# A change to a kernel

A Trainium2 kernel in raw Bass for eight cores. Each change is traced through the code before it is run; then its result is given, and at the end why.

## The inputs

From the reference program:

~~~python
kernel_name = 'mk_vit_tower_d4_tok_img256_r4_aff801'
~~~

The reference program's inputs, by name, type and shape, before any split over the cores:

~~~text
x: float32 [8, 64, 128, 64]
L0_tok_W: float32 [64, 1152]
L0_attn_Wq: float32 [64, 64]
L0_attn_bq: float32 [64]
L0_attn_Wk: float32 [64, 64]
L0_attn_bk: float32 [64]
L0_attn_Wv: float32 [64, 64]
L0_attn_bv: float32 [64]
L0_attn_Wo: float32 [64, 64]
L0_attn_bo: float32 [64]
L0_attn_shift_logits: float32 [4, 4]
L0_attn_alibi_slope: float32 [4]
L0_ffn_router_w: float32 [8, 64]
L0_ffn_w1: float32 [8, 64, 64]
L0_ffn_b1: float32 [8, 64]
L0_ffn_w2: float32 [8, 64, 64]
L0_ffn_b2: float32 [8, 64]
L1_attn_Wq: float32 [64, 64]
L1_attn_Wk: float32 [64, 64]
L1_attn_Wv: float32 [64, 64]
L1_attn_Wm: float32 [64, 64]
L1_attn_W1: float32 [128, 128]
L1_attn_W2: float32 [128, 64]
L1_attn_g1: float32 [64]
L1_attn_b1: float32 [64]
L1_attn_g2: float32 [64]
L1_attn_b2: float32 [64]
L1_ffn_Wg: float32 [8, 64]
L1_ffn_bg: float32 [8]
L1_ffn_W1: float32 [8, 256, 64]
L1_ffn_b1: float32 [8, 256]
L1_ffn_W2: float32 [8, 64, 256]
L1_ffn_b2: float32 [8, 64]
L2_attn_Wq: float32 [64, 64]
L2_attn_Wk: float32 [64, 64]
L2_ffn_Wg: float32 [64, 8]
L2_ffn_bg: float32 [8]
L2_ffn_W1: float32 [8, 64, 256]
L2_ffn_b1: float32 [8, 256]
L2_ffn_W2: float32 [8, 256, 64]
L2_ffn_b2: float32 [8, 64]
L3_attn_Wk: float32 [64, 64]
L3_attn_Wv: float32 [64, 64]
L3_attn_Wr: float32 [64, 64]
L3_attn_Wo: float32 [64, 64]
L3_attn_Wk_ffn: float32 [64, 256]
L3_attn_Wv_ffn: float32 [256, 64]
L3_attn_Wr_ffn: float32 [64, 64]
L3_attn_g1: float32 [64]
L3_attn_b1: float32 [64]
L3_attn_g2: float32 [64]
L3_attn_b2: float32 [64]
L3_attn_spatial_decay: float32 [64]
L3_attn_spatial_first: float32 [64]
L3_ffn_W1: float32 [64, 256]
L3_ffn_b1: float32 [256]
L3_ffn_Wg: float32 [256, 8]
L3_ffn_bg: float32 [8]
L3_ffn_Wd: float32 [8, 256, 64]
L3_ffn_bd: float32 [8, 64]
~~~

## The kernel

This version passes the check below. Parts that the changes do not touch are left out, as marked.

~~~python
import numpy as np
import concourse.bass as bass
from concourse import mybir
from contextlib import ExitStack
F32 = mybir.dt.float32
U32 = mybir.dt.uint32
FR = mybir.dt.float32r
ALU = mybir.AluOpType
ACT = mybir.ActivationFunctionType
AX = mybir.AxisListType.X
B = 1
CORES = 8
# ... lines 13 to 17 left out
L = V * NP
TT = L // 128
HALF = L // 2
# ... lines 21 to 23 left out
EPS = 1e-5
# ... lines 25 to 49 left out
    "moe3": [("w1", HID), ("b1", 2), ("wr", 2 * E), ("w2", 2 * E * C), ("b2", E * C), ("br", TT * E)],
}
def columns(image):
    at, out = 0, {}
    for name, n in IMAGES[image]:
        out[name] = (at, n)
        at += n
    return out, at
class Memory:
    def __init__(self, nc, ctx):
        self.nc, self.ctx, self.open = nc, ctx, []
        self.stored = nc.alloc_semaphore("stored")
        self.loaded = {n: nc.alloc_semaphore(f"loaded_{n}") for n in (*IMAGES, "ident", "iota", "pos")}
        self.h = self.sb("h", [128, B, TT, C])
        self.ident = self.sb("ident", [128, 128])
# ... lines 65 to 71 stand in the diff
        self.xn = self.sb("xn", [128, TT, C])
        self.xc = self.sb("xc", [128, TT, C])
        self.pick = self.sb("pick", [128, 4 * 128], FR)
        self.bs = self.sb("bs", [128, TT, 6])
        self.mv = self.sb("mv", [128, TT, 2])
        self.ve = self.sb("ve", [128, TT])
        self.rs = self.sb("rs", [128, TT])
        self.images = {n: self.sb(f"img_{n}", [128, columns(n)[1]]) for n in IMAGES}
        self.pairs = [ctx.enter_context(nc.psum_tensor(f"banks{k}", [128, 1024], F32)) for k in range(4)]
        self.bank = [self.pairs[k // 2][:, 512 * (k % 2):512 * (k % 2) + 512] for k in range(8)]
    def sb(self, name, shape, dt=F32):
        return self.ctx.enter_context(self.nc.sbuf_tensor(name, shape, dt))
def per_tile(stat, width=C):
    return stat.unsqueeze(2).to_broadcast([128, stat.shape[1], width])
def of_parity(t, r):
    return t[:, r::2]
def of_half(t, g):
# ... lines 89 to 96 stand in the diff
            wait_source(g)
        bs, mv, at = part(mem.bs, g), part(mem.mv, g), 6 * m + 3 * g
        for k in range(TT // 2):
            ins = nc.vector.bn_stats(bs[:, k, :], source(g)[:, k])
        ins.then_inc(steps, 1)
        dve.wait_ge(steps, at + 1)
        for k in range(TT // 2):
# ... lines 104 to 112 stand in the diff
        if doubled:
# ... lines 114 to 128 stand in the diff
def open_sems(nc, mem, stage, names):
    sems = {n: nc.alloc_semaphore(f"{stage}_{n}") for n in names}
    mem.open.extend(sems.values())
    return sems
def close_sems(nc, mem):
    nc.clear_and_free_semaphores(mem.open)
    nc.all_engine_barrier()
    mem.open = []
def input_ready(dve, before):
    def wait(g):
        if before:
            signal, *counts = before.kept
            dve.wait_ge(signal, counts[g])
    return wait
class Stage:
# ... lines 144 to 148 left out
def stage_tok(nc, mem, ctx, x, images):
    sb = lambda n, s: ctx.enter_context(nc.sbuf_tensor(n, s, F32))
# ... lines 151 to 153 left out
    S = open_sems(nc, mem, "tok", ("x_first", "x_second", "edge", "zeroed", "fold_psum", "folded",
# ... lines 155 to 171 left out
    def on_sync(sp):
        load(sp, "tok")
        load_x(sp, 0, (0, 5))
        load_x(sp, 0, (5, 9))
        load_x(sp, 0, (9, 13))
        load_x(sp, 0, (13, 16))
        load_edge(sp, 0)
        sp.dma_start(mem.ident[:], images["ident"]).then_inc(mem.loaded["ident"], 16)
        load(sp, "attn0")
        sp.dma_start(mem.pos[:], images["pos"]).then_inc(mem.loaded["pos"], 16)
        load(sp, "moe0")
        sp.dma_start(mem.iota[:].rearrange("p t e -> p (t e)"), images["iota"]).then_inc(mem.loaded["iota"], 16)
        for name in ("attn1", "moe1", "attn2", "moe2", "attn3", "moe3"):
            load(sp, name)
    def on_pool(pool):
# ... lines 187 to 192 stand in the diff
    def on_vector(dve):
        dve.wait_ge(S["fold_psum"], 2)
        to, part = fold_part(1)
        nc.vector.tensor_copy(to, part).then_inc(S["folded"], 1)
        attn0_setup_vector(nc, dve, mem)
        h = mem.h[:, 0].rearrange("p (s q r) c -> p s r q c", s=2, q=2)
        dve.wait_ge(S["turned"], 1)
        for s in range(2):
            nc.vector.tensor_copy(h[:, s], turned[:, 256 * s:256 * s + 256].rearrange("p (r q c) -> p r q c", r=2, q=2)
                                  ).then_inc(S["kept"], 1)
    def on_scalar(act):
        load_x(act, 1, (0, 5))
        load_x(act, 1, (5, 9))
        load_x(act, 1, (9, 13))
        load_x(act, 1, (13, 16))
        load_edge(act, 1)
        act.wait_ge(S["fold_psum"], 1)
        to, part = fold_part(0)
        nc.scalar.activation(to, part, ACT.Copy).then_inc(S["folded"], 1)
# ... lines 212 to 217 left out
    def on_tensor(pe):
# ... lines 219 to 226 left out
        pe.wait_ge(S["zeroed"], 1)
# ... lines 228 to 249 left out
def image_part(mem, stage, name, rows=slice(0, 128)):
# ... lines 251 to 253 left out
def turn_pairs(nc, pe, tokens, mem, S, banks):
    for k in range(TT // 2):
        if k % 2 == 0:
            pe.wait_ge(S["xn_ready"], k // 2 + 1)
# ... lines 258 to 282 left out
def gate_vector(nc, dve, mem, S, gate, scores, bias):
# ... lines 284 to 292 left out
    if bias is None:
        step(nc.vector.tensor_copy(by_parity, scores))
    else:
        step(nc.vector.tensor_tensor(by_parity, scores, bias.rearrange("p (r x) -> p r x", r=2), ALU.add))
# ... lines 297 to 324 left out
    else:
# ... lines 326 to 331 left out
        step(nc.vector.reciprocal(wtop[:, 0], dif[:]))
        own()
        nc.vector.tensor_tensor(cw[:], hot[:, 0], per_tile(wtop[:, 0], E), ALU.mult).then_inc(S["weights_ready"], 1)
def gate_scalar(nc, act, S, gate):
    act.wait_ge(S["picked"], 1)
    if gate.top2:
        nc.scalar.activation(gate.ex[:, :, 0], gate.dif[:], ACT.Tanh, scale=0.5).then_inc(S["exp_ready"], 1)
    else:
        nc.scalar.activation(gate.ex[:], gate.lg[:], ACT.Exp).then_inc(S["exp_ready"], 1)
# ... lines 341 to 372 left out
def stage_moe0(nc, mem, ctx, stage, before):
    PAIRS = E // 2
    sb = lambda n, s, d=F32: ctx.enter_context(nc.sbuf_tensor(f"{stage}_{n}", s, d))
    w = weights_of(mem, stage)
    b1, w2 = w("b1"), w("w2")
    xt = sb("xt", [128, HALF])
    hid = sb("hid", [128, PAIRS, L])
    cwt = sb("cwt", [128, L], FR)
    ot = sb("ot", [128, HALF])
    gate = Gate(sb, True)
    S = open_sems(nc, mem, stage, LN_SEMS + XT_SEMS + GATE_SEMS + (
        "hidden", "hid_ready", "cwt_zeroed", "cwt_psum", "cwt_ready", "spread_psum", "weighed", "ot_psum", "ot_ready", "out_psum",
        "h_plus_xn", "kept"))
    HB, SC, T = mem.pairs[0:2], mem.bank[4:6], mem.bank[6:8]
# ... lines 387 to 393 stand in the diff
    def on_vector(dve):
        dve.wait_ge(mem.loaded["iota"], 16)
        layernorm_vector(nc, dve, mem, 0, S, input_ready(dve, before))
        pairs_vector(nc, dve, S, T, xt)
        gate_vector(nc, dve, mem, S, gate, mem.pairs[2].rearrange("p (r x) -> p r x", r=2)[:, :, 0:TT // 2 * E], None)
        cwt_vector(nc, dve, S, cwt, T)
        for p in range(PAIRS):
            dve.wait_ge(S["hid_ready"], p + 1)
            dve.wait_ge(S["spread_psum"], p + 1)
            nc.vector.tensor_tensor(hid[:, p], hid[:, p], CB[p][:], ALU.mult).then_inc(S["weighed"], 1)
        dve.wait_ge(S["h_plus_xn"], 1)
        dve.wait_ge(S["out_psum"], 1)
        for g in range(2):
            half = of_half(mem.h[:, 0], g)
# ... lines 408 to 413 stand in the diff
            act.wait_ge(S["hidden"], p + 1)
            nc.scalar.activation(hid[:, p], HB[p % 2][:], ACT.Gelu, bias=b1[:, p:p + 1]).then_inc(S["hid_ready"], 1)
            if p == 0:
                gate_scalar(nc, act, S, gate)
        cwt_scalar(nc, act, S, cwt, T)
        act.wait_ge(S["ot_psum"], 1)
        nc.scalar.activation(ot[:], OT, ACT.Copy).then_inc(S["ot_ready"], 1)
    def on_tensor(pe):
        pe.wait_ge(mem.loaded[stage], 16)
        fill(nc, mem, mem.bank[0], 11)
        turn_pairs(nc, pe, mem.xn, mem, S, T)
        pe.wait_ge(S["xt_ready"], 2)
        score_pairs(nc, pe, S, xt, w("wr"), SC)
        for p in range(PAIRS):
# ... lines 428 to 452 left out
def stage_moe_wide(nc, mem, ctx, stage, before):
    PAIRS, CHUNKS, UNITS, AHEAD, RING = E // 2, 2 * E, E, 8, 10
    relu = stage == "moe1"
    sb = lambda n, s, d=F32: ctx.enter_context(nc.sbuf_tensor(f"{stage}_{n}", s, d))
    w = weights_of(mem, stage)
    b1, w2, b2 = w("b1"), w("w2"), w("b2")
    xt = sb("xt", [128, HALF])
    hid = sb("hid", [128, RING, L])
    cwt = sb("cwt", [128, L], FR)
    cwb = sb("cwb", [128, PAIRS, L])
    wy = sb("wy", [128, PAIRS, L])
    gate = Gate(sb, True)
    S = open_sems(nc, mem, stage, LN_SEMS + XT_SEMS + GATE_SEMS + (
        "hidden", "hid_ready", "cwt_zeroed", "cwt_psum", "cwt_ready", "spread_psum", "spread_ready", "half_experts", "experts", "weighed",
        "summed", "out_psum", "kept"))
    HB, SC, T = mem.pairs[0:2], mem.bank[4:6], mem.bank[6:8]
    CB = mem.pairs[3]
    Y = (mem.pairs[2], mem.pairs[2], mem.pairs[3], mem.pairs[2])
    OUT = mem.bank[0:2]
# ... lines 472 to 478 stand in the diff
        layernorm_vector(nc, dve, mem, 0, S, input_ready(dve, before))
        pairs_vector(nc, dve, S, T, xt)
        gate_vector(nc, dve, mem, S, gate, mem.pairs[2].rearrange("p (r x) -> p r x", r=2)[:, :, 0:TT // 2 * E], w("br"))
        cwt_vector(nc, dve, S, cwt, T)
        for p in range(PAIRS - 1):
            dve.wait_ge(S["experts"], p + 1)
            dve.wait_ge(S["spread_ready"], p + 1)
            nc.vector.scalar_tensor_tensor(wy[:, p], Y[p][:], b2[:, p:p + 1], cwb[:, p], ALU.add, ALU.mult
                                           ).then_inc(S["weighed"], 1)
            if p:
                dve.wait_ge(S["weighed"], p + 1)
                if p == 2:
                    dve.wait_ge(S["summed"], 1)
                nc.vector.tensor_tensor(wy[:, 0], wy[:, 0], wy[:, p], ALU.add).then_inc(S["summed"], 1)
        p = PAIRS - 1
        dve.wait_ge(S["spread_ready"], p + 1)
        for r in range(2):
            cols = slice(512 * r, 512 * r + 512)
            dve.wait_ge(S["experts"], p + 1 + r)
            nc.vector.scalar_tensor_tensor(wy[:, p, cols], Y[p][:, cols], b2[:, p:p + 1], cwb[:, p, cols], ALU.add, ALU.mult
                                           ).then_inc(S["weighed"], 1)
        for r in range(2):
            dve.wait_ge(S["out_psum"], r + 1)
            half = of_parity(mem.h[:, 0], r)
# ... lines 503 to 508 stand in the diff
            if n >= RING:
                u = (n - RING) // 2
                act.wait_ge(S["half_experts" if u % 2 == 0 else "experts"], u // 2 + 1)
            act.wait_ge(S["hidden"], n + 1)
            chunk = chunk_of(n)
            nc.scalar.activation(hid[:, n % RING], HB[n % 2][:], ACT.Relu if relu else ACT.Gelu,
                                 bias=b1[:, chunk:chunk + 1]).then_inc(S["hid_ready"], 1)
        def spread(p):
            act.wait_ge(S["spread_psum"], p + 1)
            nc.scalar.activation(cwb[:, p], CB[:], ACT.Copy).then_inc(S["spread_ready"], 1)
        for n in range(2):
            evict(n)
        gate_scalar(nc, act, S, gate)
        for n in range(2, AHEAD):
# ... lines 523 to 528 left out
    def on_tensor(pe):
        pe.wait_ge(mem.loaded[stage], 16)
        fill(nc, mem, mem.bank[4], 20 if relu else 11)
# ... lines 532 to 537 left out
        def unit(u):
            p, part = u // 2, u % 2
            if part == 0:
# ... lines 541 to 547 left out
            for r in range(2):
                for e in range(2):
                    at = C * (4 * p + 2 * e + part)
                    last = nc.tensor.matmul(Y[p][C * e:C * e + C, 512 * r:512 * r + 512], w2[:, at:at + C],
                                            hid[:, (2 * u + e) % RING, 512 * r:512 * r + 512],
                                            start=(part == 0), stop=(part == 1))
                if part == 1 and (r == 1 or p == PAIRS - 1):
                    last.then_inc(S["experts"], 1)
            if part == 0:
# ... lines 557 to 588 left out
def stage_moe3(nc, mem, ctx, stage, before):
    sb = lambda n, s, d=F32: ctx.enter_context(nc.sbuf_tensor(f"{stage}_{n}", s, d))
    w = weights_of(mem, stage)
    b1, wr, w2, b2d = w("b1"), w("wr"), w("w2"), w("b2", slice(0, TT * E))
    xt = sb("xt", [128, HALF])
    hid = sb("hid", [128, 2, L])
    cwt = sb("cwt", [TT * E, 128])
    prod = sb("prod", [128, 2, 512])
    parts = sb("parts", [128, 2, E, C])
    res = sb("res", [128, TT, C])
    gate = Gate(sb, False)
    S = open_sems(nc, mem, stage, LN_SEMS + XT_SEMS + GATE_SEMS + (
        "hidden", "hid_ready", "experts", "weighed", "summed", "parted", "folding", "folded", "cwt_psum", "cwt_ready", "bias_psum", "h_plus_bias", "kept"))
    HB, SC, T = mem.pairs[0:2], mem.bank[4], mem.bank[6:8]
    Y = (mem.bank[5], *mem.bank[0:4])
# ... lines 604 to 610 stand in the diff
            nc.gpsimd.tensor_tensor(part[:, 0:4], part[:, 0:4], part[:, 4:8], ALU.add).then_inc(S["folding"], 1)
            pool.wait_ge(S["folding"], 2 * n + 1)
            nc.gpsimd.tensor_tensor(part[:, 0:2], part[:, 0:2], part[:, 2:4], ALU.add).then_inc(S["folding"], 1)
            pool.wait_ge(S["folding"], 2 * n + 2)
            nc.gpsimd.tensor_tensor(res[:, j], part[:, 0], part[:, 1], ALU.add).then_inc(S["folded"], 1)
    def on_vector(dve):
        dve.wait_ge(mem.loaded[stage], 16)
        layernorm_vector(nc, dve, mem, 0, S, input_ready(dve, before))
        pairs_vector(nc, dve, S, T, xt)
        gate_vector(nc, dve, mem, S, gate, SC[:, 0:TT * E].rearrange("p (r x) -> p r x", r=2), w("br"))
        def add_bias():
            dve.wait_ge(S["bias_psum"], 1)
            nc.vector.tensor_tensor(mem.h[:, 0], mem.h[:, 0], BB.rearrange("p (t c) -> p t c", c=C), ALU.add
                                    ).then_inc(S["h_plus_bias"], 1)
        def weigh(n):
# ... lines 626 to 637 left out
        def keep(r):
            dve.wait_ge(S["summed"], 2 if r == 0 else 5)
            dve.wait_ge(S["folded"], 2 if r == 0 else 3)
            dve.wait_ge(S["h_plus_bias"], 1)
            half = of_parity(mem.h[:, 0], r)
            nc.vector.tensor_tensor(half, half, res[:, 4 * r:4 * r + 4], ALU.add).then_inc(S["kept"], 1)
        dve.wait_ge(S["weights_ready"], 1)
        weigh(0)
        weigh(1)
        total(0)
        weigh(2)
        total(1)
        add_bias()
        weigh(3)
        total(2)
        total(3)
        keep(0)
        weigh(4)
# ... lines 656 to 663 stand in the diff
            for c in range(2):
                act.wait_ge(S["hidden"], c + 1)
                nc.scalar.activation(hid[:, c, cols], HB[c][:, cols], ACT.Gelu, bias=b1[:, c:c + 1]
                                     ).then_inc(S["hid_ready"], 1)
        gate_scalar(nc, act, S, gate)
        act.wait_ge(S["cwt_psum"], 1)
        nc.scalar.activation(cwt[:], CT[0:TT * E, 0:128], ACT.Copy).then_inc(S["cwt_ready"], 1)
        for n, j in enumerate(BY_SCALAR):
            act.wait_ge(S["experts"], j + 1)
            if n >= 2:
                act.wait_ge(S["folded"], n - 1)
            for e in range(E):
                ins = nc.scalar.activation(parts[:, n % 2, e], Y[j % 5][:, C * e:C * e + C], ACT.Copy,
                                           scale=gate.cw[:, j, e:e + 1])
            ins.then_inc(S["parted"], 1)
# ... lines 679 to 719 left out
def stage_attn2(nc, mem, ctx, stage, before):
    sb = lambda n, s, d=F32: ctx.enter_context(nc.sbuf_tensor(f"{stage}_{n}", s, d))
# ... lines 722 to 725 left out
    top = sb("top", [128, TT])
    total = sb("total", [128, TT])
    inverse = sb("inverse", [128, TT])
    p = sb("p", [128, 2, L])
    pt = sb("pt", [128, 2, L])
    part = sb("part", [128, 2, 128])
    S = open_sems(nc, mem, stage, LN_SEMS + XT_SEMS + (
        "projected", "q_even", "q_odd", "k_ready", "scored", "topped", "exped", "p_turned", "pt_ready", "mixed",
        "part_ready", "gathered", "recip", "added"))
    TQ = mem.bank[0:2]
    SC = mem.pairs[1:3]
    PT = mem.bank[6:8]
    T = mem.bank[2:4]
    KB = mem.bank[4]
# ... lines 740 to 746 stand in the diff
        dve.wait_ge(S["projected"], 3)
        nc.vector.tensor_scalar(qs[:, cols(1)], TQ[1], C ** -0.5, None, ALU.mult).then_inc(S["q_odd"], 1)
        def maximum(u):
            dve.wait_ge(S["scored"], u + 1)
            nc.vector.tensor_reduce(top[:, u:u + 1], SC[u % 2][:], AX, ALU.max, negate=True).then_inc(S["topped"], 1)
        def copy_pt(u):
            dve.wait_ge(S["p_turned"], 2 * u + 2)
            nc.vector.tensor_copy(pt[:, u % 2, cols(1)], PT[1]).then_inc(S["pt_ready"], 1)
            nc.vector.reciprocal(inverse[:, u:u + 1], total[:, u:u + 1]).then_inc(S["recip"], 1)
        def finish(u):
            dve.wait_ge(S["gathered"], u + 1)
            dve.wait_ge(S["recip"], u + 1)
            nc.vector.scalar_tensor_tensor(mem.h[:, 0, u, :], TQ[u % 2][:, 128:128 + C], inverse[:, u:u + 1],
                                           mem.h[:, 0, u, :], ALU.mult, ALU.add).then_inc(S["added"], 1)
        for u in range(TT + 3):
            if u < TT:
                maximum(u)
            if 1 <= u <= TT:
                copy_pt(u - 1)
# ... lines 766 to 771 stand in the diff
        act.wait_ge(S["projected"], 2)
        nc.scalar.activation(qs[:, cols(0)], TQ[0], ACT.Copy, scale=C ** -0.5).then_inc(S["q_even"], 1)
        def exponentials(u):
            act.wait_ge(S["topped"], u + 1)
            if u >= 2:
                act.wait_ge(S["p_turned"], 2 * u - 2)
            nc.scalar.activation(p[:, u % 2, :], SC[u % 2][:], ACT.Exp, bias=top[:, u:u + 1],
                                 accum_out=total[:, u:u + 1]).then_inc(S["exped"], 1)
        def copy_pt(u):
            act.wait_ge(S["p_turned"], 2 * u + 1)
            nc.scalar.activation(pt[:, u % 2, cols(0)], PT[0], ACT.Copy).then_inc(S["pt_ready"], 1)
        def copy_part(u):
            act.wait_ge(S["mixed"], u + 1)
            if u >= 2:
                act.wait_ge(S["gathered"], u - 1)
            nc.scalar.activation(part[:, u % 2], TQ[u % 2][:, 0:128], ACT.Copy).then_inc(S["part_ready"], 1)
# ... lines 788 to 794 left out
    def on_tensor(pe):
# ... lines 796 to 834 left out
        def gather(u):
            pe.wait_ge(S["part_ready"], u + 1)
            nc.tensor.matmul(TQ[u % 2][:, 128:128 + C], part[:, u % 2], image_part(mem, "moe0", "fold"),
# ... lines 838 to 851 left out
def stage_attn1(nc, mem, ctx, stage, before):
    sb = lambda n, s, d=F32: ctx.enter_context(nc.sbuf_tensor(f"{stage}_{n}", s, d))
# ... lines 854 to 864 left out
    S = open_sems(nc, mem, stage, LN_SEMS + XT_SEMS + (
        "ones", "relu", "q_psum", "q_parts", "q_feat", "kv_psum", "k_parts", "k_feat", "v_ready", "kv_sum", "kvm_ready",
        "num_psum", "den_ready", "den_inverse", "num_ready", "msg_turned", "msgt_ready", "merged", "mg_turned",
        "mt_ready", "up", "up_ready", "down", "scaled", "h_plus_xn", "h_plus_bias", "kept"))
    T = mem.bank[0:2]
    Q = mem.bank[2]
    UP = mem.bank[2:4]
    KV = mem.bank[4:6]
    KS = mem.bank[6]
    MO = mem.bank[6:8]
    def cols(r):
        return slice(512 * r, 512 * r + 512)
    def four(bank, width):
        return bank[:, 0:4 * width].rearrange("p (k c) -> p k c", c=width)
    xn = mem.xn
# ... lines 880 to 893 stand in the diff
        pairs_vector(nc, dve, S, T, xt)
        for r in range(2):
            dve.wait_ge(S["k_parts"], r + 1)
            nc.vector.tensor_scalar(kr[:, r], four(KV[r], 2 * C)[:, :, 0:C], 0.0, None, ALU.max).then_inc(S["relu"], 1)
        for r in range(2):
            dve.wait_ge(S["relu"], r + 1)
            nc.vector.scalar_tensor_tensor(kf[:, r], ke[:, r], 1.0, kr[:, r], ALU.min, ALU.add
                                           ).then_inc(S["k_feat"], 1)
        dve.wait_ge(S["q_parts"], 1)
        nc.vector.scalar_tensor_tensor(qf[:], qe[:], 1.0, qr[:], ALU.min, ALU.add).then_inc(S["q_feat"], 1)
        head = w("head")
        dve.wait_ge(S["kv_sum"], 1)
        nc.vector.tensor_tensor(kvm[:, 0:C], KS[:, 0:C], head, ALU.mult)
        nc.vector.tensor_scalar(kvm[:, C:C + H1], head[:, 0:C:D1], KS[:, C:C + 1], None, ALU.mult
                                ).then_inc(S["kvm_ready"], 1)
        for r in range(2):
# ... lines 910 to 913 left out
            nc.vector.reciprocal(den[:, r], den[:, r]).then_inc(S["den_inverse"], 1)
            dve.wait_ge(S["den_inverse"], r + 1)
            nc.vector.tensor_tensor(of_parity(num, r).rearrange("p k (h d) -> p k h d", d=D1),
# ... lines 917 to 919 left out
        normalise(nc, dve, mem, lambda r: four(MO[r], C), lambda r: of_parity(mg, r), 1, S,
                  lambda r: dve.wait_ge(S["merged"], 1), of_parity)
        dve.wait_ge(S["mg_turned"], 2)
        nc.vector.tensor_scalar(mt[:, 256:512], T[1][:, 0:256], w("g1"), w("b1"), ALU.mult, ALU.add
                                ).then_inc(S["mt_ready"], 1)
        normalise(nc, dve, mem, lambda r: four(MO[r], C), lambda r: of_parity(mn, r), 2, S,
                  lambda r: dve.wait_ge(S["down"], r + 1), of_parity)
        dve.wait_ge(S["h_plus_bias"], 1)
        for r in range(2):
            part = of_parity(mn, r)
            dve.wait_ge(S["xn_ready"], 4 + r + 1)
            nc.vector.tensor_tensor(part, part, w("g2").unsqueeze(1).to_broadcast([128, TT // 2, C]), ALU.mult
                                    ).then_inc(S["scaled"], 1)
        dve.wait_ge(S["scaled"], 2)
        for g in range(2):
# ... lines 935 to 942 stand in the diff
            nc.scalar.activation(ke[:, r], four(KV[r], 2 * C)[:, :, 0:C], ACT.Exp).then_inc(S["k_parts"], 1)
        act.wait_ge(S["ones"], 1)
        for r in range(2):
            act.wait_ge(S["relu"], r + 1)
            nc.scalar.activation(vs[:, r, :, 0:C], four(KV[r], 2 * C)[:, :, C:2 * C], ACT.Copy).then_inc(S["v_ready"], 1)
        act.wait_ge(S["q_psum"], 1)
        nc.scalar.activation(qe[:], Q, ACT.Exp)
# ... lines 950 to 961 stand in the diff
        pe.wait_ge(mem.loaded[stage], 16)
        fill(nc, mem, UP[1], 6)
        turn_pairs(nc, pe, xn, mem, S, T)
        pe.wait_ge(S["xt_ready"], 2)
        for k in range(TT // 2):
            for r in range(2):
                last = nc.tensor.matmul(KV[r][:, 128 * k:128 * k + 128], xt[rows_of(r), tile(k)], w("wkv")[rows_of(r)],
                                        start=True, stop=True)
                if k == 3:
                    last.then_inc(S["kv_psum"], 1)
        for r in range(2):
            last = nc.tensor.matmul(Q[rows_of(r)], w("wq")[rows_of(r)], xt[rows_of(r)], start=True, stop=True)
        last.then_inc(S["q_psum"], 1)
        for r in range(2):
# ... lines 976 to 1005 left out
        pe.wait_ge(S["xn_ready"], 4)
# ... lines 1007 to 1022 left out
class Attn0:
    def __init__(self, mem, ctx):
        sb = lambda n, s, d=F32: ctx.enter_context(mem.nc.sbuf_tensor(f"attn0_{n}", s, d))
# ... lines 1026 to 1041 left out
        self.zeroed, self.steps, self.exped = (mem.nc.alloc_semaphore(f"early_{n}") for n in ("zeroed", "steps", "setup_exp"))
def attn0_zero(nc, pool, mem):
    own = mem.attn0
    zeroed = own.zeroed
    nc.gpsimd.memset(own.xp[:, 0:SMAX], 0.0).then_inc(zeroed, 1)
    nc.gpsimd.memset(own.xs[:], 0.0).then_inc(zeroed, 1)
    nc.gpsimd.memset(own.vw[:], 1.0).then_inc(zeroed, 1)
    nc.gpsimd.memset(own.qd[:], 0.0).then_inc(zeroed, 1)
    nc.gpsimd.memset(own.cn[:], 0.0).then_inc(zeroed, 1)
    pool.wait_ge(zeroed, 5)
    nc.gpsimd.memset(own.ctx_t[C:C + 1, :], 1.0).then_inc(zeroed, 1)
    for n, first in enumerate(SHIFTS):
        last = SHIFTS[n + 1] if n < 3 else L
        pool.wait_ge(zeroed, 6 + n)
        nc.gpsimd.memset(own.xs[C:C + 1, first:last], n + 1.0).then_inc(zeroed, 1)
    for n, (part, block_at) in enumerate(((64, NQ - 2), (32, NQ - 1), (64, NQ - 1))):
        pool.wait_ge(zeroed, 10 + n)
        nc.gpsimd.memset(own.vw[part:part + 32, block_at, C:C + 1], 0.0).then_inc(zeroed, 1)
    pool.wait_ge(zeroed, 13)
def attn0_setup_vector(nc, dve, mem):
    own = mem.attn0
# ... lines 1063 to 1072 left out
    nc.vector.reciprocal(own.srec[:], own.ssum[:]).then_inc(steps, 1)
# ... lines 1074 to 1080 left out
    nc.vector.reciprocal(own.wrec[:], own.ws[:, 0:1]).then_inc(steps, 1)
# ... lines 1082 to 1087 left out
def attn0_setup_scalar(nc, act, mem):
    own = mem.attn0
    act.wait_ge(own.steps, 3)
    nc.scalar.activation(own.setup[:, 0], image_part(mem, "attn0", "shift"), ACT.Exp, bias=own.smax[:]
                         ).then_inc(own.exped, 1)
    nc.scalar.activation(own.setup[:, 1], image_part(mem, "attn0", "svals"), ACT.Exp, scale=own.nslope[:]
                         ).then_inc(own.exped, 1)
def stage_attn0(nc, mem, ctx, stage, before):
    sb = lambda n, s, d=F32: ctx.enter_context(nc.sbuf_tensor(f"{stage}_{n}", s, d))
    w = weights_of(mem, stage)
    own = mem.attn0
# ... lines 1099 to 1109 left out
    S = open_sems(nc, mem, stage, LN_SEMS + (
# ... lines 1111 to 1116 left out
    PB = mem.bank[4:6]
    CB = mem.bank[6:8]
    VB = (CB[0], CB[1], TB[0], TB[1])
    NG = NQ // 4
    LAST = NG - 1
    def tokens_of(buffer, half):
        return buffer[:, SMAX:SMAX + L].rearrange("c (v s n) -> c s n v", s=2, n=8)[:, half]
    def by_patch(bank):
        return bank.rearrange("c (n v) -> c n v", n=8)
    def sums(n):
        return CB[n % 2][:, 0:4 * (C + 1)].rearrange("p (b c) -> p b c", c=C + 1)
    def head_rows(hd):
        return slice(QB * hd, QB * hd + QB)
    def quarter(bank, part):
        return bank[:, 256 * part:256 * part + 256].rearrange("c (b q) -> c b q", q=QB)
# ... lines 1132 to 1138 stand in the diff
        pool.wait_ge(S["far_ready"], 1)
        nc.gpsimd.tensor_tensor(xs[0:C, CUT:L], far[:, 8:8 + L - CUT], far[:, 0:L - CUT], ALU.add).then_inc(S["xs_far"], 1)
        def keep_window(n):
            pool.wait_ge(S["mixed"], n + 1)
            nc.gpsimd.tensor_tensor(p[:, n % 2], p[:, n % 2], w("keep").unsqueeze(1).to_broadcast([128, 4, KW]),
                                    ALU.mult).then_inc(S["in_window"], 1)
        def scale_selection(n):
            pool.wait_ge(S["rec_ready"], n + 1)
            if n >= 2:
                pool.wait_ge(S["ctx_psum"], n - 1)
            nc.gpsimd.tensor_tensor(sel[:, n % 2], w("selq").unsqueeze(1).to_broadcast([128, 4, QB]),
                                    per_tile(rec[:, n % 2], QB), ALU.mult).then_inc(S["sel_ready"], 1)
        for n in range(NG + 3):
            if n < LAST:
# ... lines 1153 to 1155 left out
    def on_vector(dve):
        normalise(nc, dve, mem, lambda g: of_half(mem.h[:, 0], g), lambda g: of_half(twice, g), 0, S,
                  input_ready(dve, before), doubled=True)
# ... lines 1159 to 1168 left out
        def queries(part):
            dve.wait_ge(S["q_psum"], 2)
            for hd in range(H0):
                rows = head_rows(hd)
                ins = nc.vector.tensor_scalar(qd[rows, 16 + 8 * part:24 + 8 * part, hd, :], quarter(TB[1], part)[rows],
# ... lines 1174 to 1192 left out
        def divide(n):
# ... lines 1194 to 1196 left out
            nc.vector.reciprocal(rec[:, n % 2], sums(n)[:, :, C]).then_inc(S["rec_ready"], 1)
# ... lines 1198 to 1200 left out
        for n in range(1, NG + 4):
            if n < NG:
                maximum(n)
            if n == 2:
                to, part = value_part(3)
                dve.wait_ge(S["v_psum"], 4)
                nc.vector.tensor_copy(to, part).then_inc(S["v_vector"], 1)
# ... lines 1208 to 1215 left out
                nc.vector.tensor_tensor(pt[:, LAST % 2].rearrange("p (g q) -> p g q", q=QB),
                                        PB[LAST % 2][0:KW].rearrange("p (g q) -> p g q", q=QB),
                                        w("keept")[0:KW].unsqueeze(1).to_broadcast([KW, 16, QB]), ALU.mult
                                        ).then_inc(S["pt_masked"], 1)
            if n - 4 >= LAST - 1:
                divide(n - 4)
        dve.wait_ge(S["rec_ready"], NG)
        dve.wait_ge(S["ctx_psum"], LAST - 1)
        for hd in range(H0 // 2, H0):
            rows, cols = head_rows(hd), slice(DH0 * hd, DH0 * hd + DH0)
            ins = nc.vector.tensor_copy(cn[rows, LAST % 2, :, cols], sums(LAST)[rows, :, cols])
        ins.then_inc(S["cn_second"], 1)
        dve.wait_ge(S["out_psum"], 1)
        for g in range(2):
            half = of_half(mem.h[:, 0], g)
# ... lines 1231 to 1236 stand in the diff
        nc.scalar.activation(kt[:, SMAX:SMAX + 512], PB[0], ACT.Identity, bias=w("bk")).then_inc(S["k_first"], 1)
        act.wait_ge(S["q_psum"], 1)
        for part in range(2):
            for hd in range(H0):
                rows = head_rows(hd)
                ins = nc.scalar.activation(qd[rows, 8 * part:8 * part + 8, hd, :], quarter(TB[0], part)[rows], ACT.Identity,
                                           bias=bq[rows, :], scale=DH0 ** -0.5)
            ins.then_inc(S["q_first"], 1)
        def values(m):
            to, part = value_part(m)
            act.wait_ge(S["v_psum"], m + 1)
            nc.scalar.activation(to, part, ACT.Copy).then_inc(S["v_scalar"], 1)
        def exponentials(n):
            act.wait_ge(S["topped"], n + 1)
            if n >= 2:
                act.wait_ge(S["mixed"], n - 1)
            for k in range(4):
                nc.scalar.activation(e[:, n % 2, k, :], SB[n % 2][:, SW * k:SW * k + SW], ACT.Exp,
                                     bias=top[:, n % 2, k:k + 1]).then_inc(S["exped"], 1)
# ... lines 1256 to 1288 left out
    def on_tensor(pe):
# ... lines 1290 to 1295 left out
        for half in range(2):
            pe.wait_ge(S["xn_ready"], half + 1)
# ... lines 1298 to 1410 left out
def stage_attn3(nc, mem, ctx, stage, before):
    first_half, second_half = slice(0, C), slice(C, 128)
    sb = lambda n, s: ctx.enter_context(nc.sbuf_tensor(f"{stage}_{n}", s, F32))
# ... lines 1414 to 1420 left out
        sb(n, [128, HALF]) for n in ("a1", "e1", "a2", "e2", "top", "ev", "num", "den", "sr"))
    sy = sb("sy", [128, HALF])
    h2 = sb("h2", [128, HALF])
    relu, kk = sb("relu", [128, 4, HALF]), sb("kk", [128, 2, L])
    th, gated = sb("th", [128, 2, TT // 2, C]), sb("gated", [128, TT, C])
    S = open_sems(nc, mem, stage, LN_SEMS + (
        "consts", "x0_var", "x0_rstd", "x0_ready", "turned", "ht_ready", "kvr", "wkv", "logs", "exps", "sr_ready",
        "sy_ready", "x1_psum", "x1_ready", "turned2", "h2_ready", "up", "relu_ready", "kk_ready", "gate_psum",
        "th_ready", "down", "h_plus_x1", "gated", "kept"))
    ZT = mem.bank[0:2]
    K, VALUE, R = mem.bank[2:5]
    X1 = mem.bank[0:2]
    GATE = mem.bank[0:2]
    DOWN = (mem.bank[2], mem.bank[3])
    ZT2 = mem.bank[2:4]
    UP = mem.bank[4:8]
    def in_halves(t, half, r):
        return t[C * half:C * half + C].rearrange("c (v m two) -> c two m v", m=8, two=2)[:, r]
    def bank_half(bank, half, rows):
        return bank_mv(bank[rows])[:, :, V // 2 * half:V // 2 * (half + 1)]
# ... lines 1441 to 1451 stand in the diff
        dve.wait_ge(mem.loaded[stage], 16)
        nc.vector.memset(o[first_half, 0:1], -1e38)
        nc.vector.memset(p[first_half, 0:1], 0.0)
        nc.vector.memset(q[first_half, 0:1], 0.0)
        nc.vector.tensor_scalar(wu[:, 0:1], w("decay"), 1.0 / L, None, ALU.mult)
        nc.vector.tensor_scalar(wu[:, 1:2], w("first"), 1.0 / L, None, ALU.mult).then_inc(S["consts"], 1)
# ... lines 1458 to 1464 stand in the diff
                                    w("b1")[first_half], ALU.mult, ALU.add).then_inc(S["ht_ready"], 1)
        dve.wait_ge(S["x0_rstd"], 1)
        nc.vector.tensor_tensor(x0[:], mem.xc[:], per_tile(rs0[:]), ALU.mult).then_inc(S["x0_ready"], 1)
        done = [0]
        def step(ins):
            done[0] += 1
            ins.then_inc(S["wkv"], 1)
            return done[0]
        before, after = slice(0, HALF), slice(1, HALF + 1)
        def scan(state, half, decay, add, first, op0, op1):
            rows = slice(C * half, C * half + C)
            return step(nc.vector.tensor_tensor_scan(state[rows, after], decay[rows], add[rows],
                                                     state[rows, 0:1] if half else first, op0, op1))
        def hand_on(state):
            return step(nc.vector.tensor_copy(state[second_half, 0:1], state[first_half, HALF:HALF + 1]))
# ... lines 1480 to 1519 left out
        d = step(nc.vector.reciprocal(den[:], den[:]))
# ... lines 1521 to 1532 left out
        for r in range(2):
            nc.vector.tensor_tensor(of_parity(x1, r), of_parity(x0, r), by_tile(X1[r][:, 0:256]), ALU.add
                                    ).then_inc(S["x1_ready"], 1)
        normalise(nc, dve, mem, lambda r: of_parity(x1, r), lambda r: of_parity(z, r), 1, S,
                  lambda r: dve.wait_ge(S["x1_ready"], r + 1), of_parity)
        dve.wait_ge(S["turned2"], 2)
        nc.vector.tensor_scalar(h2[:, 256:512], ZT2[1][:, 0:256], w("g2"), w("b2"), ALU.mult, ALU.add
                                ).then_inc(S["h2_ready"], 1)
        for c in range(2):
            for r in range(2):
                dve.wait_ge(S["relu_ready"], 2 * c + r + 1)
                nc.vector.tensor_tensor(kk[:, c, 512 * r:512 * r + 512], UP[2 * c + r], relu[:, 2 * c + r], ALU.mult
                                        ).then_inc(S["kk_ready"], 1)
        dve.wait_ge(S["h_plus_x1"], 1)
        for r in range(2):
            dve.wait_ge(S["th_ready"], r + 1)
            dve.wait_ge(S["down"], r + 1)
            nc.vector.scalar_tensor_tensor(of_parity(gated, r), th[:, r], 1.0, by_tile(DOWN[r][:, 0:256]),
                                           ALU.add, ALU.mult).then_inc(S["gated"], 1)
            dve.wait_ge(S["gated"], r + 1)
            h = of_parity(mem.h[:, 0], r)
# ... lines 1554 to 1559 stand in the diff
                                 bias=w("b1")[first_half], scale=w("g1")[first_half]).then_inc(S["ht_ready"], 1)
        for n, log in enumerate((a2, e2, a1, e1)):
            act.wait_ge(S["logs"], n + 1)
# ... lines 1563 to 1568 stand in the diff
        for n in range(4):
            act.wait_ge(S["up"], n + 1)
            nc.scalar.activation(relu[:, n], UP[n], ACT.Relu).then_inc(S["relu_ready"], 1)
        act.wait_ge(S["gate_psum"], 1)
        for r in range(2):
            nc.scalar.activation(th[:, r], by_tile(GATE[r][:, 0:256]), ACT.Tanh, scale=0.5).then_inc(S["th_ready"], 1)
    def on_tensor(pe):
        def columns_of(u):
            return slice(C * u, C * u + C)
        for r in range(2):
            if r == 0:
                fill(nc, mem, UP[3], 10)
            pe.wait_ge(S["xn_ready"], r + 1)
            for k in range(TT // 2):
                last = nc.tensor.transpose(ZT[r][0:C, 128 * k:128 * k + 128], z[:, 2 * k + r], mem.ident[:])
# ... lines 1584 to 1597 left out
        pe.wait_ge(S["xn_ready"], 4)
# ... lines 1599 to 1636 left out
        mem = Memory(nc, ctx)
# ... lines 1638 to 1815 left out
~~~

## The check

Each version is built for the chip and then run in the instruction-level simulator with its race detector on. The run must end, and the outputs must be finite and agree with the reference within bounds. A version can fail by a data race, a semaphore race, a deadlock, NaN or inf, wrong values, a read of memory that it has not written, or a refusal by the build. The simulator fills memory that was never written with NaN and refuses most reads of bytes that still belong to an earlier tile.

## Change 1, to the kernel above

~~~diff
--- before.py
+++ after.py
@@ -65,7 +65,8 @@
         self.halves = self.sb("halves", [128, TT])
         self.eps = self.sb("eps", [128, TT])
         self.carrier = self.sb("carrier", [128, 1])
-        self.spare = self.sb("spare", [128, 1])
+        self.spare, self.tables = self.sb("spare", [128, 32]), 0
+        self.eps_squared = self.sb("eps_squared", [128, 1])
         self.zeros = self.sb("zeros", [128, 256])
         self.iota = self.sb("iota", [128, TT, E])
         self.pos = self.sb("pos", [1, L])
@@ -89,8 +90,7 @@
     return t[:, 4 * g:4 * g + 4]
 def layernorm_vector(nc, dve, mem, m, sems, wait_source=None):
     normalise(nc, dve, mem, lambda g: of_half(mem.h[:, 0], g), lambda g: of_half(mem.xn, g), m, sems, wait_source)
-def normalise(nc, dve, mem, source, out, m, sems, wait_source=None, part=of_half,
-              variance=(EPS, None, ALU.add), doubled=False):
+def normalise(nc, dve, mem, source, out, m, sems, wait_source=None, part=of_half, doubled=False):
     steps = sems["ln_steps"]
     for g in range(2):
         if wait_source:
@@ -104,9 +104,10 @@
             ins = nc.vector.bn_aggr(mv[:, k, :], bs[:, k, :])
         ins.then_inc(steps, 1)
         dve.wait_ge(steps, at + 2)
-        nc.vector.tensor_scalar(part(mem.ve, g), mv[:, :, 1], *variance).then_inc(sems["stats_ready"], 1)
         nc.vector.tensor_tensor(part(mem.xc, g), source(g), per_tile(mv[:, :, 0]), ALU.subtract).then_inc(steps, 1)
     for g in range(2):
+        dve.wait_ge(sems["std_ready"], 2 * m + g + 1)
+        nc.vector.reciprocal(part(mem.rs, g), part(mem.ve, g)).then_inc(sems["rstd_ready"], 1)
         dve.wait_ge(steps, 6 * m + 3 * g + 3)
         dve.wait_ge(sems["rstd_ready"], 2 * m + g + 1)
         centred, scale = part(mem.xc, g), per_tile(part(mem.rs, g))
@@ -114,15 +115,18 @@
             centred = centred.unsqueeze(2).to_broadcast([128, TT // 2, 2, C])
             scale = part(mem.rs, g).unsqueeze(2).unsqueeze(3).to_broadcast([128, TT // 2, 2, C])
         nc.vector.tensor_tensor(out(g), centred, scale, ALU.mult).then_inc(sems["xn_ready"], 1)
-def layernorm_pool(nc, pool, mem, m, sems, part=of_half):
+def layernorm_scalar(nc, act, mem, m, sems, part=of_half, scale=1.0, eps=None):
+    table_of(nc, mem, ACT.Sqrt)
     for g in range(2):
-        pool.wait_ge(sems["stats_ready"], 2 * m + g + 1)
-        nc.gpsimd.tensor_tensor(part(mem.rs, g), part(mem.ve, g), part(mem.halves, g), ALU.pow).then_inc(sems["rstd_ready"], 1)
-LN_SEMS = ("ln_steps", "stats_ready", "rstd_ready", "xn_ready")
+        act.wait_ge(sems["ln_steps"], 6 * m + 3 * g + 2)
+        nc.scalar.activation(part(mem.ve, g), part(mem.mv, g)[:, :, 1], ACT.Sqrt, scale=scale,
+                             bias=mem.eps[:, 0:1] if eps is None else eps).then_inc(sems["std_ready"], 1)
+LN_SEMS = ("ln_steps", "std_ready", "rstd_ready", "xn_ready")
 def carry_wait(nc, mem):
     nc.vector.tensor_copy(mem.carrier[:], mem.eps[:, 0:1])
 def table_of(nc, mem, function):
-    nc.scalar.activation(mem.spare[:], mem.eps[:, 0:1], function)
+    nc.scalar.activation(mem.spare[:, mem.tables:mem.tables + 1], mem.eps[:, 0:1], function)
+    mem.tables += 1
 def fill(nc, mem, bank, n):
     for _ in range(n):
         nc.tensor.matmul(bank[:, 0:256], mem.zeros[:, 0:128], mem.zeros[:], start=True, stop=True)
@@ -187,6 +191,7 @@
         nc.gpsimd.memset(mem.zeros[:], 0.0).then_inc(S["zeroed"], 1)
         nc.gpsimd.memset(mem.halves[:], -0.5)
         nc.gpsimd.memset(mem.eps[:], EPS)
+        nc.gpsimd.memset(mem.eps_squared[:], EPS * EPS).then_inc(S["zeroed"], 1)
         attn0_zero(nc, pool, mem)
         pool.wait_ge(mem.loaded["moe0"], 16)
         nc.gpsimd.tensor_copy(mem.pick[:], image_part(mem, "moe0", "pick"))
@@ -387,7 +392,6 @@
     CB = (mem.pairs[2], mem.pairs[0], mem.pairs[1], mem.pairs[3])
     OT, OUT = mem.bank[4], mem.bank[5]
     def on_pool(pool):
-        layernorm_pool(nc, pool, mem, 0, S)
         nc.gpsimd.memset(cwt[:].bitcast(F32), 0.0).then_inc(S["cwt_zeroed"], 1)
         pool.wait_ge(S["xn_ready"], 2)
         nc.gpsimd.tensor_tensor(mem.h[:, 0, :, :], mem.h[:, 0, :, :], mem.xn[:], ALU.add).then_inc(S["h_plus_xn"], 1)
@@ -408,6 +412,8 @@
             nc.vector.tensor_tensor(half, half, OUT[:, 256 * g:256 * g + 256].rearrange("p (t c) -> p t c", c=C), ALU.add
                                     ).then_inc(S["kept"], 1)
     def on_scalar(act):
+        layernorm_scalar(nc, act, mem, 0, S)
+        table_of(nc, mem, ACT.Gelu)
         act.wait_ge(mem.loaded[stage], 16)
         pairs_scalar(nc, act, S, T, xt)
         for p in range(PAIRS):
@@ -472,7 +478,6 @@
     def chunk_of(n):
         return 4 * (n // 4) + 2 * (n % 2) + n // 2 % 2
     def on_pool(pool):
-        layernorm_pool(nc, pool, mem, 0, S)
         nc.gpsimd.memset(cwt[:].bitcast(F32), 0.0).then_inc(S["cwt_zeroed"], 1)
     def on_vector(dve):
         dve.wait_ge(mem.loaded[stage], 16)
@@ -503,6 +508,8 @@
             nc.vector.tensor_tensor(half, half, OUT[r][:, 0:256].rearrange("p (k c) -> p k c", c=C), ALU.add
                                     ).then_inc(S["kept"], 1)
     def on_scalar(act):
+        layernorm_scalar(nc, act, mem, 0, S)
+        table_of(nc, mem, ACT.Tanh if relu else ACT.Gelu)
         act.wait_ge(mem.loaded[stage], 16)
         pairs_scalar(nc, act, S, T, xt)
         def evict(n):
@@ -604,7 +611,6 @@
     CT, BB = mem.bank[6], mem.bank[7]
     BY_VECTOR, BY_SCALAR = (0, 2, 4, 6, 7), (1, 3, 5)
     def on_pool(pool):
-        layernorm_pool(nc, pool, mem, 0, S)
         for n, j in enumerate(BY_SCALAR):
             pool.wait_ge(S["parted"], n + 1)
             part = parts[:, n % 2]
@@ -656,8 +662,9 @@
         total(4)
         keep(1)
     def on_scalar(act):
+        layernorm_scalar(nc, act, mem, 0, S)
+        table_of(nc, mem, ACT.Gelu)
         act.wait_ge(mem.loaded[stage], 16)
-        table_of(nc, mem, ACT.Gelu)
         pairs_scalar(nc, act, S, T, xt)
         for r in range(2):
             cols = slice(512 * r, 512 * r + 512)
@@ -740,7 +747,7 @@
     def cols(half):
         return slice(512 * half, 512 * half + 512)
     def on_pool(pool):
-        layernorm_pool(nc, pool, mem, 0, S)
+        pass
     def on_vector(dve):
         layernorm_vector(nc, dve, mem, 0, S, input_ready(dve, before))
         pairs_vector(nc, dve, S, T, xt)
@@ -766,6 +773,8 @@
             if u >= 3:
                 finish(u - 3)
     def on_scalar(act):
+        layernorm_scalar(nc, act, mem, 0, S)
+        table_of(nc, mem, ACT.Exp)
         pairs_scalar(nc, act, S, T, xt)
         act.wait_ge(S["projected"], 1)
         nc.scalar.activation(ks[:], KB, ACT.Copy).then_inc(S["k_ready"], 1)
@@ -880,14 +889,11 @@
     def on_pool(pool):
         pool.wait_ge(mem.loaded[stage], 16)
         nc.gpsimd.memset(vs[:], 1.0).then_inc(S["ones"], 1)
-        layernorm_pool(nc, pool, mem, 0, S)
         pool.wait_ge(S["xn_ready"], 2)
         nc.gpsimd.tensor_tensor(mem.h[:, 0], mem.h[:, 0], xn[:], ALU.add).then_inc(S["h_plus_xn"], 1)
         pool.wait_ge(S["h_plus_xn"], 1)
         nc.gpsimd.tensor_tensor(mem.h[:, 0], mem.h[:, 0], w("b2").unsqueeze(1).to_broadcast([128, TT, C]), ALU.add
                                 ).then_inc(S["h_plus_bias"], 1)
-        layernorm_pool(nc, pool, mem, 1, S, of_parity)
-        layernorm_pool(nc, pool, mem, 2, S, of_parity)
     def on_vector(dve):
         dve.wait_ge(mem.loaded[stage], 16)
         layernorm_vector(nc, dve, mem, 0, S, input_ready(dve, before))
@@ -935,8 +941,9 @@
             h = of_half(mem.h[:, 0], g)
             nc.vector.tensor_tensor(h, h, of_half(mn, g), ALU.add).then_inc(S["kept"], 1)
     def on_scalar(act):
+        layernorm_scalar(nc, act, mem, 0, S)
+        table_of(nc, mem, ACT.Exp)
         act.wait_ge(mem.loaded[stage], 16)
-        table_of(nc, mem, ACT.Exp)
         pairs_scalar(nc, act, S, T, xt)
         for r in range(2):
             act.wait_ge(S["kv_psum"], r + 1)
@@ -950,12 +957,14 @@
         nc.scalar.activation(qr[:], Q, ACT.Relu).then_inc(S["q_parts"], 1)
         act.wait_ge(S["msg_turned"], 1)
         nc.scalar.activation(msgt[:], T[0], ACT.Copy).then_inc(S["msgt_ready"], 1)
+        layernorm_scalar(nc, act, mem, 1, S, of_parity)
         act.wait_ge(S["mg_turned"], 1)
         nc.scalar.activation(mt[:, 0:256], T[0][:, 0:256], ACT.Identity, bias=w("b1"), scale=w("g1")
                              ).then_inc(S["mt_ready"], 1)
         for r in range(2):
             act.wait_ge(S["up"], r + 1)
             nc.scalar.activation(up[:, cols(r)], UP[r], ACT.Relu).then_inc(S["up_ready"], 1)
+        layernorm_scalar(nc, act, mem, 2, S, of_parity)
     def on_tensor(pe):
         def tile(k):
             return slice(128 * k, 128 * k + 128)
@@ -1132,7 +1141,6 @@
     def value_part(m):
         return vw[:, 8 * m:8 * m + 8, 0:C], VB[m][0:KW, :].rearrange("p (b c) -> p b c", c=C)
     def on_pool(pool):
-        layernorm_pool(nc, pool, mem, 0, S)
         pool.wait_ge(S["xp_odd"], 1)
         pool.wait_ge(S["xp_even"], 1)
         nc.gpsimd.tensor_tensor(far[:], xp[0:C, CUT + 4:L + 12], xp[0:C, CUT:L + 8], ALU.add).then_inc(S["far_ready"], 1)
@@ -1231,6 +1239,9 @@
             nc.vector.tensor_tensor(half, half, SB[0][:, 256 * g:256 * g + 256].rearrange("p (t c) -> p t c", c=C), ALU.add
                                     ).then_inc(S["added"], 1)
     def on_scalar(act):
+        act.wait_ge(own.zeroed, 1)
+        layernorm_scalar(nc, act, mem, 0, S)
+        table_of(nc, mem, ACT.Exp)
         act.wait_ge(S["turned"], 1)
         nc.scalar.activation(tokens_of(xp, 0), by_patch(TB[0]), ACT.Copy).then_inc(S["xp_even"], 1)
         act.wait_ge(S["k_psum"], 1)
@@ -1441,11 +1452,11 @@
     def by_tile(bank):
         return bank.rearrange("p (t c) -> p t c", c=C)
     def on_pool(pool):
-        layernorm_pool(nc, pool, mem, 0, S, of_parity)
+        pass
+        pool.wait_ge(S["ln_steps"], 5)
         nc.gpsimd.tensor_tensor(ve0[:], mem.mv[:, :, 1], mem.eps[:], ALU.add).then_inc(S["x0_var"], 1)
         pool.wait_ge(S["x0_var"], 1)
         nc.gpsimd.tensor_tensor(rs0[:], ve0[:], mem.halves[:], ALU.pow).then_inc(S["x0_rstd"], 1)
-        layernorm_pool(nc, pool, mem, 1, S, of_parity)
         pool.wait_ge(S["x1_ready"], 2)
         nc.gpsimd.tensor_tensor(mem.h[:, 0], mem.h[:, 0], x1[:], ALU.add).then_inc(S["h_plus_x1"], 1)
     def on_vector(dve):
@@ -1458,7 +1469,7 @@
         dve.wait_ge(S["consts"], 1)
         nc.vector.tensor_copy(wrow[:], wu[:, 0:1].to_broadcast([128, HALF])).then_inc(S["consts"], 1)
         normalise(nc, dve, mem, lambda r: of_parity(mem.h[:, 0], r), lambda r: of_parity(z, r), 0, S,
-                  part=of_parity, variance=(1.0 + EPS, EPS * EPS, ALU.mult, ALU.add))
+                  part=of_parity)
         dve.wait_ge(S["turned"], 2)
         for half in range(2):
             nc.vector.tensor_scalar(in_halves(ht, half, 1), bank_half(ZT[1], half, first_half), w("g1")[first_half],
@@ -1554,6 +1565,8 @@
             nc.vector.scalar_tensor_tensor(h, of_parity(gated, r), 0.5, h, ALU.mult, ALU.add).then_inc(S["kept"], 1)
     def on_scalar(act):
         act.wait_ge(mem.loaded[stage], 16)
+        layernorm_scalar(nc, act, mem, 0, S, of_parity, 1.0 + EPS, mem.eps_squared[:])
+        table_of(nc, mem, ACT.Exp)
         act.wait_ge(S["turned"], 1)
         for half in range(2):
             nc.scalar.activation(in_halves(ht, half, 0), bank_half(ZT[0], half, first_half), ACT.Identity,
@@ -1563,6 +1576,7 @@
             nc.scalar.activation(log[:], log[:], ACT.Exp).then_inc(S["exps"], 1)
         act.wait_ge(S["kvr"], 3)
         nc.scalar.activation(sr[:], R, ACT.Tanh, scale=0.5).then_inc(S["sr_ready"], 1)
+        layernorm_scalar(nc, act, mem, 1, S, of_parity)
         act.wait_ge(S["turned2"], 1)
         nc.scalar.activation(h2[:, 0:256], ZT2[0][:, 0:256], ACT.Identity, bias=w("b2"), scale=w("g2")
                              ).then_inc(S["h2_ready"], 1)
~~~

### Trace

1. Hunks in order.
 - Memory: `spare` grows from one column to 32, a Python counter `tables` is added, and `eps_squared` [128,1] is new.
 - normalise: `variance` and the DVE write of `mem.ve` go. DVE now waits `std_ready` and writes `mem.rs` by reciprocal.
 - layernorm_pool becomes layernorm_scalar: ACT reads `mem.mv` and writes `mem.ve`. LN_SEMS swaps `stats_ready` for `std_ready`. `table_of` writes one column per call.
 - tok pool: an `eps_squared` memset gives a second increment of `S["zeroed"]`.
 - moe0, moe_wide, moe3, attn2, attn1, attn0, attn3: Pool calls are removed and ACT calls plus table loads added. attn3 Pool gains a wait `ln_steps` >= 5.

2. Counts of `ln_steps`, with `at = 6*m + 3*g`. At m=0, g=0, bn_stats gives 1, bn_aggr gives 2 and the subtraction gives 3. At g=1 the values are 4, 5 and 6. ACT waits `6*m + 3*g + 2`, so 2 then 5; at m=1 it waits 8 and 11, and at m=2 (attn1) 14 and 17. Each is the bn_aggr value of its half. Only DVE increments this semaphore, and its queue is strict FIFO, so no other increment can meet those waits.

3. `std_ready` and `rstd_ready`. ACT increments std once per g, and DVE waits `2*m + g + 1`: 1, 2, then 3, 4, then 5, 6. The reciprocal increments rstd, and DVE waits that same number before the multiplication reads `mem.rs`. The skill page on VectorE says a DRAIN does not make a same-engine read-after-write safe; here the `rstd_ready` wait makes it so.

4. Can ACT overwrite `mem.ve` at m=1 while the m=0 reciprocal still reads it? ACT needs `ln_steps` 8. DVE reaches that only after it waited for `rstd_ready` 2, which the m=0, g=1 reciprocal set. Can bn_aggr overwrite `mem.mv` while ACT reads it? DVE waited `std_ready` 2 first. Across stages the same DVE program order carries both.

5. Arithmetic. The old default was (var + EPS)^-0.5. The new one is 1/sqrt(1.0*var + EPS) with `mem.eps[:, 0:1]` as bias. attn3 was var*(1+EPS) + EPS*EPS, and the new call passes `1.0 + EPS` and `mem.eps_squared[:]`. They agree. `part(mem.mv, g)[:, :, 1]` is [128,4] for both half and parity, and so is `part(mem.ve, g)`. ACTIVATE takes a [128,1] SBUF bias and an immediate scale, so the operands are legal. Each Sqrt is followed by other functions; the table switch costs time only.

6. Who writes `mem.eps` before ACT's first new read? Pool runs memset zeros, halves, eps, eps_squared and then attn0_zero, whose first memset increments `own.zeroed`. attn0's scalar code has `act.wait_ge(own.zeroed, 1)` before the Sqrt table call. Each Q7 core runs its queue in order, and an instruction completes only when all eight are done, so an increment by the xp memset follows the eps writes. ACT reads `eps_squared` much later, behind the same wait.

7. Second increment of `S["zeroed"]`. PE waits for 1, and the zeros memset comes first on the same queue, so 1 means zeros. Is the increment to 2 loose against the later clear? Pool goes on to `pool.wait_ge(zeroed, 5)` and then 13, on memsets behind it, so it has completed before Pool leaves tok.

8. `spare` columns. Printed layernorm_scalar calls: attn0 1, moe0 1, attn1 3, moe1 1, attn2 1, moe2 1, attn3 2, moe3 1, making 11. Printed explicit calls add 8, so 19 columns of 32. Calls in left-out lines would have to exceed 13 to run out. Separate columns also mean no repeated write of the same bytes.

9. Deadlock in attn1. ACT does `msgt_ready`, then layernorm 1 (8, 11). DVE needs `merged`, which follows the message copies already issued. `mg_turned` follows xn_ready 3 and 4, and ACT waits for it only afterwards. Then `up_ready` comes before layernorm 2, which needs `down`. ACT is never ahead of what it must supply.

10. Deadlock in attn3. ACT issues ht, the exps and sr before layernorm 1. DVE reaches normalise 1 through the exps, sr and x1, all earlier. `turned2` comes after. In attn0 and the moe stages the normalisation heads both queues. No cycle shows in the printed lines.

11. attn3 Pool. `pool.wait_ge(S["ln_steps"], 5)` covers both bn_aggr parts, so the full `mem.mv[:, :, 1]` is written. The m=1 rewrite of `mem.mv` comes after `dve.wait_ge(S["x0_rstd"], 1)`, so Pool's read is over. `h_plus_x1` still waits `x1_ready` 2.

12. Removed pacing. In moe0 and moe_wide, Pool used to wait for statistics before `memset(cwt...)`; now the memset can run as soon as Pool enters the stage. With attn2's Pool empty, moe2's memset may follow moe1's at once if no barrier stands between. Does `cwt` share bytes with buffers of an earlier stage still in use? The allocation contexts and barriers stand in the left-out lines from 1638. attn1's `memset(vs)` is gated only by its image load, which shows one fresh stage buffer written early, but it does not settle moe2's. This stays open. Within a stage, `cwt` has no earlier user, and `cwt_zeroed` is still given.

13. Other removed waits. In attn0 Pool waits xp_odd and xp_even; in attn1 Pool waits `xn_ready` 2 before touching `mem.h`, and by then both subtractions that read `mem.h` are complete, since DVE waited for ln_steps 6. moe0's `h_plus_xn` has the same gate. moe3 Pool starts on `parted`. No remaining printed wait names `stats_ready`.

14. Space. The growth is 31*4 + 4 = 128 bytes per partition, small, and the total cannot be formed.

15. Weighing. Every new dependency traced is counted correctly. The riskiest new access is ACT's read of `mem.eps` in attn0, closed by `act.wait_ge(own.zeroed, 1)`. What remains is the earlier `cwt` memset, which would be a data race if stage buffers alias without a barrier; no printed line shows that. The forecast is a pass, with a race as the main alternative.

Verdict before the run: it passes the check (chance of passing: 70 in 100).

### Result

The version failed with a data race.

~~~text
RaceCondition: Single-core race (core 0)
WRITE(attn0_xs) without proper synchronization with prior op WRITE(attn0_xs) which is Pool instruction #10, but this WRITE is only synchronized with Pool instructions through #9.
Prior Instruction I-76 :  PL Memset out=[dt.float32@attn0_xs_set:[[1088, 65], [1, 1088]]] mode=Const constant=0  update:S[early_zeroed]++1
Current Instruction I-213 : DVE TensorTensor wait:S[attn0_near_ready]>=1 out=[dt.float32@attn0_xs_set:[[1088, 64], [1, 576]]] in=[dt.float32@attn0_near_set+8:[[584, 64], [1, 576]], dt.float32@attn0_near_set:[[584, 64], [1, 576]]] op=AluOpType.add  update:S[attn0_xs_near]++1
~~~

## Trying a fix

The message pairs Pool's memset of all of `xs` (I-76, #10) with DVE's add into `xs` (I-213), whose knowledge of Pool ends at #9. In `attn0_zero` the `xp` memset gives `early_zeroed` 1 and the `xs` memset gives 2, so #9 matches the new `act.wait_ge(own.zeroed, 1)`, carried to DVE by `std_ready`. Before, Pool passed `pool.wait_ge(zeroed, 13)` and only then ran `layernorm_pool`, whose `rstd_ready` told DVE of all 13 memsets. Removing that call in attn0 cut this edge. The memsets of `vw`, `qd`, `cn` and `ctx_t` lose it too. A repair can order all 13 (5 + 1 + 4 + 3) before attn0's users. ACT's wait serves: it precedes ACT's own writes, `std_ready` carries it to DVE, and `xn_ready` carries it to PE.

~~~diff
--- before.py
+++ after.py
@@ -1240,5 +1240,5 @@
                                     ).then_inc(S["added"], 1)
     def on_scalar(act):
-        act.wait_ge(own.zeroed, 1)
+        act.wait_ge(own.zeroed, 13)
         layernorm_scalar(nc, act, mem, 0, S)
         table_of(nc, mem, ACT.Exp)
~~~

Count 13 is the last one `attn0_zero` gives, and Pool itself waits for it in tok, so ACT's wait can be met and adds no cycle. The square roots follow it, so DVE's multiplications and everything after them are ordered behind every memset. No space or increment changes. The main risk is a second race hidden so far: the `cwt` memsets in moe0 and the wide stages lost their pacing, and the buffer placement stands in left-out lines. Chance of passing: 77 in 100.

The patched version passed the check.

The pass confirms that ACT's wait for 13 orders the memsets before attn0's users, and it bears out that no race over the earlier `cwt` memsets lay hidden here; the patched version was not run on a chip. The patch cures the fault. It holds attn0's first ACT table call and the square roots behind it until the last memset is done, and keeps the rest of the change.

## Why change 1 failed

The deciding rule comes from the message and the overview page that the Trainium skill gives: engines are ordered only by semaphores, and a wait on a compute instruction's increment carries that engine's own earlier compute and, of other engines' work, only what it had seen. Before the change, Pool's `rstd_ready` increment protected these lines: it sat on a Pool instruction behind all the memsets and vouched for every one of them.

On a chip the order is equally absent. A late memset could zero sums in `attn0_xs`. The memset is issued far earlier, so timing would likely hide it (not run).

The trace in hindsight. Step 6 closed `act.wait_ge(own.zeroed, 1)` by asking only who writes `mem.eps`. That part holds, but the order of attn0's first DVE and ACT writes after Pool's memsets now also rested on this wait. Step 13 listed the removed waits in attn0 and looked only at what Pool waits for. It never asked what DVE's wait on `rstd_ready` had carried besides the statistics. Step 15 then named the same line as closing the riskiest access, and its "What remains is the earlier `cwt` memset" was false, since the order behind the later memsets of `attn0_zero` was missing too.

The printed code shows the gap without the left-out near sum. The printed attn0 code writes `qd[rows, ...]` and parts of `vw` from both ACT and DVE, with no printed wait by either engine on `own.zeroed` above 1.

Step 12 left an earlier `cwt` memset open as a possible race. The patched version has the same memset and passes the check, so it is not this fault.

To carry over. When a step moves from one engine to another and its semaphore's producer moves with it, list every earlier access of the old producer that the wait also ordered, and check that each one that conflicts with a later access is still ordered before it, by the new path or by another. Here no other path did so for the `xs` memset in the message, and the new path's wait, for 1, did not reach it.
